# A change to a kernel

A Trainium2 kernel in raw Bass. Each change is traced through the code before it is run; then its result is given, and at the end why.

## The inputs

From the reference program:

~~~python
kernel_name = 'mk_seq_postln_d1_jaxref_r8_00c926'
~~~

The reference program's inputs, by name, type and shape:

~~~text
L0_attn_src: float32 [4, 1024, 128]
L0_attn_ln1_g: float32 [128]
L0_attn_ln1_b: float32 [128]
L0_attn_ln2_g: float32 [128]
L0_attn_ln2_b: float32 [128]
L0_attn_W1: float32 [128, 512]
L0_attn_b1: float32 [512]
L0_attn_W2: float32 [512, 128]
L0_attn_b2: float32 [128]
L0_ffn_w_q: float32 [128, 2048]
L0_ffn_bn_gamma: float32 [2048]
L0_ffn_bn_beta: float32 [2048]
L0_ffn_keys: float32 [8, 32, 2, 128]
L0_ffn_down_embed: float32 [1024, 128]
L0_ffn_up_embed: float32 [1024, 128]
~~~

## The kernel

This version passes the check below. Parts that the changes do not touch are left out, as marked.

~~~python
from contextlib import ExitStack
import concourse.bass as bass
from concourse import mybir
ALU = mybir.AluOpType
ACT = mybir.ActivationFunctionType
AX_X = mybir.AxisListType.X
F32 = mybir.dt.float32
BF16 = mybir.dt.bfloat16
F16 = mybir.dt.float16
P = 128
HEADS = 16
DH = 8
W = 32
WIN = 3 * W
GROUPS = 4
BLOCKS = P // W
VW = 33
FF = 512
FC = FF // P
PK_HEADS = 8
KEYS = 32
TOPK = 8
EXPERTS = KEYS * KEYS
EC = EXPERTS // P
PH = 2 * PK_HEADS
EPS = 1e-5
MASKED = -1e30
FAR = -200.0
SLACK = 2.0 ** -21
TABLES = "natural_log_exp_and_others"
def attention_and_product_keys(nc, x, x_wrapped, ln1_g, ln1_b, ln2_g, ln2_b, w1, b1, w2, b2, w_q, w_qT,
                               gamma, beta, keysT, downT, up, out):
    tokens = x.shape[0]
    NT = tokens // P
    NQ = NT // 4
    TB = 8
    PAIRS = NT // 2
    with ExitStack() as ctx:
        def sb(name, shape, dt=F32):
            return ctx.enter_context(nc.sbuf_tensor(name, shape, dt))
        def sem(name):
            return ctx.enter_context(nc.semaphore(name))
        def two(name, shape, dt=F32):
            return [sb(f"{name}{p}", shape, dt) for p in range(2)]
        def two_sems(name):
            return [sem(f"{name}{p}") for p in range(2)]
        ps = ctx.enter_context(nc.psum_tensor("ps", [P, 8, 512], F32))
        ident = sb("ident", [P, P])
# ... lines 49 to 61 left out
        ln1_g_all = sb("ln1_g_all", [P, P])
        ln1_b_all = sb("ln1_b_all", [P, P])
        ln2_g_all = sb("ln2_g_all", [P, P])
        ln2_b_all = sb("ln2_b_all", [P, P])
        b2_all = sb("b2_all", [P, P])
        b1_col = sb("b1_col", [P, FC])
        w1_sb = sb("w1_sb", [P, FF])
        w2_sb = sb("w2_sb", [P, FC, P])
        wq_sb = sb("wq_sb", [P, PH * P])
        wqT_sb = sb("wqT_sb", [P, PH, P])
        keysT_sb = sb("keysT_sb", [P, PH, KEYS])
        gamma_sb = sb("gamma_sb", [P, PH])
        beta_sb = sb("beta_sb", [P, PH])
        downT_sb = sb("downT_sb", [P, EXPERTS])
        up_sb = sb("up_sb", [P, EC, P])
        xT = sb("xT", [P, W + tokens + W])
        kept = sb("kept", [P, tokens])
        x4 = two("x4", [P, 4, P])
        own_x = two("own_x", [P, P])
        windows = two("windows", [P, GROUPS, P + 2 * W])
        queries = two("queries", [P, BLOCKS, 4, W])
        v_raw = two("v_raw", [WIN, BLOCKS, P])
        v_ones = two("v_ones", [WIN, BLOCKS, GROUPS, VW])
        x_tile = two("x_tile", [P, P])
        row_max = two("row_max", [P, GROUPS * BLOCKS])
        SCORES = GROUPS * BLOCKS * WIN
        arena = sb("arena", [P, 4 * SCORES])
        shifted, probs = ([arena[:, (2 * a + p) * SCORES:(2 * a + p + 1) * SCORES].rearrange("p (k c) -> p k c", c=WIN)
                           for p in range(2)] for a in range(2))
        probsT = [sb(f"probsT{g}", [WIN, BLOCKS, P]) for g in range(GROUPS)]
        rdenom = two("rdenom", [P, 8])
        rdenom_own = two("rdenom_own", [P, 8, 4])
        heads_out = two("heads_out", [P, GROUPS * BLOCKS, W])
        r1_x1 = sb("r1_x1", [P, 4, 4, P])
        r1 = [r1_x1[:, q] for q in range(2)]
        x1 = [r1_x1[:, 2 + q] for q in range(2)]
        x1_b2 = two("x1_b2", [P, 4, P])
        x_lnb = two("x_lnb", [P, 4, P])
        x1T = sb("x1T", [P, 4 * P])
        hidT = sb("hidT", [P, FC, 4 * P])
        r2 = sb("r2", [P, 4, P])
        y2 = sb("y2", [P, 4, P])
        x3 = two("x3", [P, 4, P + 1])
        stats = sb("stats", [P, 12, 6])
        moments = sb("moments", [P, 12, 2])
        var_eps = sb("var_eps", [P, 12])
        rstd = sb("rstd", [P, 12])
        cov = sb("cov", [P, P + 1])
        mean_row = sb("mean_row", [1, P])
        prod = sb("prod", [P, PH, P])
        q_mean = sb("q_mean", [P, PH])
        q_var = sb("q_var", [P, PH])
        q_rstd = sb("q_rstd", [P, PH])
        q_scale = sb("q_scale", [P, PH])
        q_shift = sb("q_shift", [P, PH])
        keys_scaled = sb("keys_scaled", [P, PH, KEYS])
        keys_shifted = sb("keys_shifted", [P, PH, KEYS])
        w_sim = sb("w_sim", [P, PH * KEYS])
# ... lines 120 to 143 left out
        RING = len(weights)
# ... lines 145 to 152 left out
        weights_in = sem("weights_in")
        ident_ready = sem("ident_ready")
        consts_ready = sem("consts_ready")
        band_ready = sem("band_ready")
        band_spread = sem("band_spread")
        mask_ready = sem("mask_ready")
        x4_in = two_sems("x4_in")
        a_transposed = sem("a_transposed")
        a_copied = sem("a_copied")
        v_in = two_sems("v_in")
        x_in = two_sems("x_in")
        operands_ready = sem("operands_ready")
        windows_ready = sem("windows_ready")
        v_ready = sem("v_ready")
# ... lines 167 to 194 left out
        x3T_done = sem("x3T_done")
        x3T_copied = sem("x3T_copied")
# ... lines 197 to 200 left out
        c_var = sem("c_var")
        c_pe = sem("c_pe")
        c_dve = sem("c_dve")
# ... lines 204 to 236 left out
        N_WEIGHTS = 15
        block = ctx.enter_context(nc.Block())
        def need(eng, s, n):
            if not isinstance(n, int) or n > 0:
                eng.wait_ge(s, n)
        def hold(eng):
            eng.sem_inc(seq, 1)
        def over_pairs(eng, n, body):
            body(0, True, False)
            with eng.Fori(1, n - 1) as i:
                body(i, False, False)
            body(n - 1, False, True)
        def bcast(ap, dim, n):
            wide = ap.unsqueeze(dim)
            return wide.broadcast_to([n if d == dim else size for d, size in enumerate(wide.shape)])
        def stretch(ap, n):
            return ap.broadcast_to(list(ap.shape[:-1]) + [n])
        def tok(t, n=P):
            return bass.ds(t * P, n)
        @block.sync
        def _(sp):
            for q in range(2):
                sp.dma_start(x4[q][:], x[q * 512:(q + 1) * 512, :].rearrange("(a p) d -> p a d", p=P)).then_inc(x4_in[q], 16)
            row = lambda v: v.rearrange("(a d) -> a d", a=1).broadcast_to([P, P])
            for dst, src in (
                (ln1_g_all[:], row(ln1_g)), (ln1_b_all[:], row(ln1_b)), (ln2_g_all[:], row(ln2_g)),
                (ln2_b_all[:], row(ln2_b)), (b2_all[:], row(b2)),
                (b1_col[:], b1), (w1_sb[:], w1), (w2_sb[:], w2.rearrange("(c p) d -> p c d", p=P)),
                (wq_sb[:], w_q), (wqT_sb[:], w_qT), (keysT_sb[:], keysT), (gamma_sb[:], gamma), (beta_sb[:], beta),
                (downT_sb[:], downT), (up_sb[:], up.rearrange("(c p) d -> p c d", p=P)),
            ):
                sp.dma_start(dst, src).then_inc(weights_in, 16)
            with sp.Fori(1, NQ // 2) as i:
                for q in range(2):
                    sp.wait_ge(a_transposed, 2 * i + q - 1)
                    sp.dma_start(x4[q][:], x[bass.ds((2 * i + q) * 512, 512), :].rearrange("(a p) d -> p a d", p=P)
                                 ).then_inc(x4_in[q], 16)
            def b1_loads(i, first, last):
                for p in range(2):
                    t = 2 * i + p
                    need(sp, v_ready, t - 1)
                    for b in range(BLOCKS):
                        sp.dma_start(v_raw[p][:, b, :], x_wrapped[bass.ds(t * P + b * W, WIN), :]).then_inc(v_in[p], 16)
                    need(sp, r1_done, t - 1)
                    sp.dma_start(x_tile[p][:], x[tok(t), :]).then_inc(x_in[p], 16)
            over_pairs(sp, PAIRS, b1_loads)
            def b2_loads(i, first, last):
                for q in range(2):
                    n = 2 * i + q
                    if first:
                        sp.wait_ge(a_transposed, NQ)
                    need(sp, xlnb_ready, n - 1)
                    sp.dma_start(x4[q][:], x[bass.ds(n * 512, 512), :].rearrange("(a p) d -> p a d", p=P)
                                 ).then_inc(x4_in[q], 16)
            over_pairs(sp, NQ // 2, b2_loads)
            def stores(i, first, last):
                for p in range(2):
                    t = 2 * i + p
                    sp.wait_ge(out_ready, t + 1)
                    sp.dma_start(out[tok(t), :], out_tile[p][:]).then_inc(stored[p], 16)
            over_pairs(sp, PAIRS, stores)
            for p in range(2):
                sp.wait_ge(stored[p], 16 * PAIRS + 16)
        @block.gpsimd
        def _(pool):
# ... lines 302 to 309 left out
            nc.gpsimd.memset(band[:], 0.0)
            nc.gpsimd.memset(ident[:], 0.0).then_inc(ident_ready, 1)
            pool.wait_ge(ident_ready, 1)
            nc.gpsimd.affine_select(out=ident[:], in_=ident[:], compare_op=ALU.not_equal, fill=1.0, base=0,
# ... lines 314 to 319 left out
            pool.wait_ge(consts_ready, 6)
            pool.wait_ge(a_copied, NQ)
            def b1_operands(i, first, last):
                for p in range(2):
                    t = 2 * i + p
                    need(pool, scores_done, GROUPS * (t - 1))
                    hold(pool)
                    nc.gpsimd.tensor_copy(own_x[p][:], xT[:, bass.ds(t * P + W, P)]).then_inc(operands_ready, 1)
                    pool.wait_ge(operands_ready, 5 * t + 1)
                    hold(pool)
                    own = own_x[p][:].rearrange("p (b j) -> p b j", b=BLOCKS)
                    for h in range(4):
                        nc.gpsimd.tensor_scalar(queries[p][:, :, h, :], own, head_in_group[:, h:h + 1], None,
                                                ALU.mult).then_inc(operands_ready, 1)
                    need(pool, v_in[p], 16 * BLOCKS * (i + 1))
                    need(pool, pv_done, GROUPS * (t - 1))
# ... lines 336 to 338 left out
            over_pairs(pool, PAIRS, b1_operands)
            pool.wait_ge(weights_in, 16 * N_WEIGHTS)
            def rsqrt(k, lo, hi):
                pool.wait_ge(var_done, k + 1)
                hold(pool)
                nc.gpsimd.tensor_tensor(rstd[:, 4 * lo:4 * hi], var_eps[:, 4 * lo:4 * hi], minus_half[:, 4 * lo:4 * hi],
                                        ALU.pow).then_inc(rstd_done, 1)
            def x_and_bias(n, i, q):
                pool.wait_ge(x4_in[q], 16 * (NQ // 2) + 16 * (i + 1))
                need(pool, r3_done, n - 1)
                hold(pool)
                nc.gpsimd.tensor_tensor(x_lnb[q][:], x4[q][:], bcast(ln2_b_all[:], 1, 4), ALU.add
                                        ).then_inc(xlnb_ready, 1)
            def x1_and_bias(n, q):
                pool.wait_ge(x1_done, n + 1)
                need(pool, r2_done, n - 1)
                hold(pool)
                nc.gpsimd.tensor_tensor(x1_b2[q][:], x1[q], bcast(b2_all[:], 1, 4), ALU.add
                                        ).then_inc(x1b2_done, 1)
# ... lines 358 to 360 left out
            x1_and_bias(0, 0)
            def b2_pool(i, first, last):
                for q in range(2):
                    n = 2 * i + q
                    rsqrt(2 * n + 2, 2 if last else 1, 2 if first and q == 0 else 3)
                    rsqrt(2 * n + 3, 0, 1)
                    if not (last and q == 1):
                        x1_and_bias(n + 1, 1 - q)
                        x_and_bias(n + 1, i + q, 1 - q)
            over_pairs(pool, NQ // 2, b2_pool)
            rsqrt(2 * NQ + 2, 2, 3)
            pool.wait_ge(c_dve, 5)
            hold(pool)
            nc.gpsimd.tensor_tensor(q_rstd[:], q_var[:], minus_half[:, 0:PH], ALU.pow).then_inc(c_pool, 1)
            pool.wait_ge(x3T_copied, NQ)
            def stage_x(t, p):
                need(pool, sim_done, t - 1)
                hold(pool)
                nc.gpsimd.tensor_copy(xT_tile[p][:], xT[:, tok(t)]).then_inc(xT_staged, 1)
            def split(t, p):
# ... lines 381 to 385 left out
                hold(pool)
                nc.gpsimd.tensor_scalar(sim_rel[:], sim_rel[:], FAR, None, ALU.max).then_inc(part_step, 1)
                pool.wait_ge(part_step, 3 * t + 2)
                need(pool, partsT_done, t)
# ... lines 390 to 394 left out
                hold(pool)
                nc.gpsimd.tensor_tensor(view[:, :, 1], rel, view[:, :, 0], ALU.subtract).then_inc(parts_done, 1)
            def candidates(t, p):
                nc.gpsimd.tensor_tensor(top_rel[:], top[p][:], stretch(top[p][:, :, 0:1], TOPK), ALU.subtract
                                        ).then_inc(top_step, 1)
                pool.wait_ge(top_step, t + 1)
                need(pool, best_done, t)
                hold(pool)
                nc.gpsimd.tensor_tensor(cand, bcast(top_rel[:, 0:PK_HEADS, :], 3, TOPK),
                                        bcast(top_rel[:, PK_HEADS:PH, :], 2, TOPK), ALU.add).then_inc(cand_ready, 1)
            def normaliser(t, p):
                pool.wait_ge(bestexp_done, t + 1)
                hold(pool)
                e = best_exp[p]
                nc.gpsimd.tensor_tensor(half_sums[:], e[:, :, 0:4], e[:, :, 4:8], ALU.add).then_inc(z_step, 1)
                pool.wait_ge(z_step, 2 * t + 1)
                hold(pool)
# ... lines 412 to 414 left out
                hold(pool)
                nc.gpsimd.tensor_tensor(z[:], quarter_sums[:, :, 0], quarter_sums[:, :, 1], ALU.add).then_inc(z_done, 1)
                pool.wait_ge(lnz_done, t + 1)
                need(pool, gridexp_done, PK_HEADS * (t - 1))
                hold(pool)
                nc.gpsimd.tensor_scalar(minus_lnz[p][:], ln_z[:], -1.0, None, ALU.mult).then_inc(minus_lnz_done, 1)
                nc.gpsimd.tensor_scalar(last_arg[:], best[p][:, :, TOPK - 1], 1.0 + SLACK, -SLACK, ALU.mult, ALU.add
                                        ).then_inc(minus_lnz_done, 1)
                pool.wait_ge(minus_lnz_done, 2 * t + 2)
                hold(pool)
                nc.gpsimd.tensor_tensor(last_arg[:], last_arg[:], minus_lnz[p][:], ALU.add).then_inc(args_done, 1)
            stage_x(0, 0)
            stage_x(1, 1)
# ... lines 428 to 431 left out
            candidates(1, 1)
            def d_pool(i, first, last):
                for p in range(2):
                    t = 2 * i + p
# ... lines 436 to 447 left out
            pool.wait_ge(d_var, NT)
            hold(pool)
            nc.gpsimd.tensor_tensor(rstd4[:], var4[:], minus_half[:, 0:1], ALU.pow).then_inc(d_rstd, 1)
        @block.tensor
        def _(pe):
            pe.wait_ge(ident_ready, 2)
            def a_transpose(i, first, last):
                for q in range(2):
                    n = 2 * i + q
                    pe.wait_ge(x4_in[q], 16 * (i + 1))
                    need(pe, a_copied, n - 1)
                    for a in range(4):
                        mm = nc.tensor.transpose(ps[:, q, a * P:(a + 1) * P], x4[q][:, a, :], ident[:])
                    mm.then_inc(a_transposed, 1)
            over_pairs(pe, NQ // 2, a_transpose)
            pe.wait_ge(consts_ready, 6)
            pe.wait_ge(band_ready, 2)
            nc.tensor.matmul(ps[:, 2, 0:WIN], spread4[:], band[:], start=True, stop=True).then_inc(band_spread, 1)
            pe.wait_ge(mask_ready, 3)
            def scores(t, p, half, mask_at):
                groups = (2 * half, 2 * half + 1)
                if half == 0:
                    pe.wait_ge(operands_ready, 5 * (t + 1))
                    pe.wait_ge(windows_ready, t + 1)
                    if isinstance(t, int) and t == 0:
                        pe.wait_ge(a_copied, NQ)
                need(pe, shift_done, 2 * (t - 1) + half + 1)
                for g in groups:
                    nc.tensor.matmul(ps[:, g, 0:BLOCKS * WIN], ident_bf[:], mask[:, mask_at], start=True, stop=False,
                                     skip_group_check=True)
                for b in range(BLOCKS):
                    for g in groups:
                        mm = nc.tensor.matmul(ps[:, g, b * WIN:(b + 1) * WIN], queries[p][:, b],
                                              windows[p][:, g, b * W:b * W + WIN], start=False, stop=True,
                                              skip_group_check=True)
                        if b == BLOCKS - 1:
                            mm.then_inc(scores_done, 1)
            def probs_transpose(t, p, half):
                pe.wait_ge(exp_done, 2 * t + half + 1)
                if half == 0:
                    need(pe, r1_done, t - 1)
                for g in (2 * half, 2 * half + 1):
                    need(pe, pt_copied, GROUPS * t + g - 1)
                    for b in range(BLOCKS):
                        mm = nc.tensor.transpose(ps[0:WIN, 4 + g % 2, b * P:(b + 1) * P],
                                                 probs[p][:, g * BLOCKS + b, :], ident[:])
                    mm.then_inc(pt_done, 1)
            def values(t, p, half):
                if half == 0:
                    pe.wait_ge(v_ready, t + 1)
                need(pe, norm_done, 2 * (t - 1) + half + 1)
                for g in (2 * half, 2 * half + 1):
                    pe.wait_ge(pt_copied, GROUPS * t + g + 1)
                    for b in range(BLOCKS):
                        k = (g % 2) * BLOCKS + b
                        mm = nc.tensor.matmul(ps[:, 6 + half, k * VW:(k + 1) * VW], probsT[g][:, b, :],
                                              v_ones[p][:, b, g, :], start=True, stop=True)
                    mm.then_inc(pv_done, 1)
            def attn_out(t, p, copied):
                pe.wait_ge(norm_done, 2 * t + 2)
                pe.wait_ge(pt_copied, copied)
                view = heads_out[p][:].rearrange("p (g b) c -> p b g c", g=GROUPS)
                for b in range(BLOCKS):
                    mm = nc.tensor.matmul(ps[32 * b:32 * b + 32, 4, 0:P], fold4[:], view[:, b], start=True, stop=True)
                mm.then_inc(attn_done, 1)
            def mask_of(r):
                return bass.ds(r * BLOCKS * WIN, BLOCKS * WIN)
            def b1_tile(t, p, r_next, first, last):
                more = not (last and p == 1)
                probs_transpose(t, p, 0)
                if more:
                    scores(t + 1, 1 - p, 0, mask_of(r_next))
                probs_transpose(t, p, 1)
                values(t, p, 0)
                if not (first and p == 0):
                    attn_out(t - 1, 1 - p, GROUPS * t + 3)
                if more:
                    scores(t + 1, 1 - p, 1, mask_of(r_next))
                values(t, p, 1)
            for half in range(2):
                scores(0, 0, half, mask_of(0))
            BP = TB // 2
# ... lines 530 to 550 left out
            def feed_forward(n, q):
                pe.wait_ge(x1_done, n + 1)
                need(pe, x1T_copied, n)
                for a in range(4):
                    mm = nc.tensor.transpose(ps[:, 0, a * P:(a + 1) * P], x1[q][:, a, :], ident[:])
                mm.then_inc(x1T_done, 1)
                pe.wait_ge(x1T_copied, n + 1)
                for c in range(FC):
# ... lines 559 to 563 left out
                for a in range(4):
                    for c in range(FC):
                        mm = nc.tensor.matmul(ps[:, 3, a * P:(a + 1) * P], hidT[:, c, a * P:(a + 1) * P],
                                              w2_sb[:, c, :], start=(c == 0), stop=(c == FC - 1))
                mm.then_inc(ff2_done, 1)
            def result_products(n, q):
                pe.wait_ge(x3_done, n + 1)
                need(pe, x3T_copied, n)
                for a in range(4):
                    mm = nc.tensor.transpose(ps[:, 4, a * P:(a + 1) * P], x3[q][:, a, 0:P], ident[:])
                mm.then_inc(x3T_done, 1)
                for a in range(4):
                    mm = nc.tensor.matmul(ps[:, 5, 0:P + 1], x3[q][:, a, 0:P], x3[q][:, a, :], start=False, stop=True,
                                          skip_group_check=True)
                mm.then_inc(gram_done, 1)
            feed_forward(0, 0)
            def b2_pe(i, first, last):
                for q in range(2):
                    if not (last and q == 1):
                        feed_forward(2 * i + q + 1, 1 - q)
                    if not (first and q == 0):
                        result_products(2 * i + q - 1, 1 - q)
            over_pairs(pe, NQ // 2, b2_pe)
            result_products(NQ - 1, 1)
            pe.wait_ge(c_dve, 1)
            nc.tensor.matmul(ps[0:1, 6, 0:P], cov[:, P:P + 1], ident[:], start=True, stop=True).then_inc(c_pe, 1)
            pe.wait_ge(c_dve, 2)
            nc.tensor.matmul(ps[:, 7, 0:P], mean_row[:], mean_row[:], start=True, stop=True).then_inc(c_pe, 1)
            pe.wait_ge(c_dve, 3)
            pe.wait_ge(x3T_copied, NQ)
            for k in range(PH):
                mm = nc.tensor.matmul(ps[:, k // 3, (k % 3) * (P + 1):(k % 3 + 1) * (P + 1)],
                                      wq_sb[:, k * P:(k + 1) * P], cov[:], start=True, stop=True)
            mm.then_inc(c_pe, 1)
            pe.wait_ge(c_dve, 8)
            for k in range(PH):
                nc.tensor.matmul(ps[:, 6, k * KEYS:(k + 1) * KEYS], wqT_sb[:, k, :], keys_scaled[:, k, :],
                                 start=True, stop=True)
            nc.tensor.matmul(ps[:, 7, :], ones[:], keys_shifted[:].rearrange("p a k -> p (a k)"), start=True, stop=True
                             ).then_inc(c_pe, 1)
            pe.wait_ge(c_dve, 10)
            def down(t, p, sims=0):
                for half in range(2):
                    if p == 1:
                        pe.wait_ge(gelu_done, 2 * t + half - 1)
                    elif half == 0:
                        need(pe, res_done, t)
                    else:
                        pe.wait_ge(partsT_copied, t + 2)
                        pe.wait_ge(sim_copied, sims)
                    for c in range(4 * half, 4 * half + 4):
                        mm = nc.tensor.matmul(ps[:, 6 + half, (c % 4) * P:(c % 4 + 1) * P],
                                              downT_sb[:, c * P:(c + 1) * P], xT[:, tok(t)], start=True, stop=True)
                    mm.then_inc(down_done, 1)
            def similarities(t, p):
                pe.wait_ge(xT_staged, t + 1)
                need(pe, partsT_copied, t)
                nc.tensor.matmul(ps[:, 7, :], xT_tile[p][:], w_sim[:], start=True, stop=True).then_inc(sim_done, 1)
            def parts_transpose(t, p):
                pe.wait_ge(parts_done, t + 1)
                pe.wait_ge(sim_copied, t + 1)
                if p == 0:
                    need(pe, gelu_done, 2 * t)
                bank = ps[:, 7, :].bitcast(F16)
                for h in range(PK_HEADS):
                    mm = nc.tensor.transpose(bank[:, h * P:(h + 1) * P], parts[:, h].rearrange("p a k -> p (a k)"),
                                             ident_h[:])
                mm.then_inc(partsT_done, 1)
            def grid(t, p, h):
                if h == 0:
                    pe.wait_ge(partsT_copied, t + 1)
                need(pe, gridexp_done, PK_HEADS * t + h - 1)
                for half in range(2):
                    mm = nc.tensor.matmul(ps[:, 2 * (h % 2) + half, :], partsT[p][:, h, :],
                                          spread_keys[:, half * 512:(half + 1) * 512], start=True, stop=True)
                mm.then_inc(grid_done, 1)
            def sum_heads(t, h):
                pe.wait_ge(weighed, PK_HEADS * t + h + 1)
                if h == 0:
                    need(pe, gated_done, t)
                for c in range(EC):
                    mm = nc.tensor.matmul(ps[:, 4 + c // 4, (c % 4) * P:(c % 4 + 1) * P],
                                          weights[h % RING][:, c * P:(c + 1) * P], ident[:], is_transpose=True,
                                          start=(h == 0 and c % 4 == 0), stop=(h == PK_HEADS - 1),
                                          skip_group_check=True)
                mm.then_inc(summed, 1)
            def up_projection(t, gelus):
                pe.wait_ge(gated_done, t + 1)
                pe.wait_ge(gelu_done, gelus)
                for c in range(EC):
                    mm = nc.tensor.matmul(ps[:, 6, 0:P], gated[:, c, :], up_sb[:, c, :], start=(c == 0),
                                          stop=(c == EC - 1))
                mm.then_inc(up_done, 1)
# ... lines 657 to 697 left out
            def copy(out_ap, in_ap):
                return nc.scalar.activation(out_ap, in_ap, ACT.Copy)
            def a_copy(i, first, last):
                for q in range(2):
                    n = 2 * i + q
                    a.wait_ge(a_transposed, n + 1)
                    copy(xT[:, bass.ds(W + n * 512, 512)], ps[:, q, :]).then_inc(a_copied, 1)
            over_pairs(a, NQ // 2, a_copy)
            def exps(t, p):
                for half in range(2):
                    a.wait_ge(shift_done, 2 * t + half + 1)
                    need(a, pt_done, GROUPS * (t - 2) + 2 * half + 2)
                    s = slice(8 * half, 8 * half + 8)
                    nc.scalar.activation(probs[p][:, s, :], shifted[p][:, s, :], ACT.Exp).then_inc(exp_done, 1)
            def probs_copy(t):
                for g in range(GROUPS):
                    a.wait_ge(pt_done, GROUPS * t + g + 1)
                    need(a, pv_done, GROUPS * (t - 1) + g + 1)
                    copy(probsT[g][:].rearrange("p b i -> p (b i)"), ps[0:WIN, 4 + g % 2, :]).then_inc(pt_copied, 1)
            exps(0, 0)
            def b1_act(i, first, last):
                for p in range(2):
                    probs_copy(2 * i + p)
                    if not (last and p == 1):
                        exps(2 * i + p + 1, 1 - p)
            over_pairs(a, PAIRS, b1_act)
            a.wait_ge(weights_in, 16 * N_WEIGHTS)
            def hidden(n):
                a.wait_ge(x1T_done, n + 1)
                need(a, ff1_done, FC * n)
                copy(x1T[:], ps[:, 0, :]).then_inc(x1T_copied, 1)
                need(a, ff2_done, n)
                for c in range(FC):
                    a.wait_ge(ff1_done, FC * n + c + 1)
                    nc.scalar.activation(hidT[:, c, :], ps[:, 1 + c % 2, :], ACT.Relu, bias=b1_col[:, c:c + 1]
                                         ).then_inc(relu_done, 1)
            def stage(n, q):
                a.wait_ge(r1_done, 4 * n + 4)
                need(a, x1_done, n - 1)
                copy(r1[q].rearrange("p a d -> p (a d)"), kept[:, bass.ds(n * 512, 512)]).then_inc(r1_staged, 1)
            def results(n, q):
                a.wait_ge(x3_done, n + 1)
                copy(kept[:, bass.ds(n * 512, 512)].rearrange("p (a d) -> p a d", a=4), x3[q][:, :, 0:P]
                     ).then_inc(x3_kept, 1)
                a.wait_ge(x3T_done, n + 1)
                copy(xT[:, bass.ds(n * 512, 512)], ps[:, 4, :]).then_inc(x3T_copied, 1)
# ... lines 744 to 746 left out
            def b2_act(i, first, last):
                for q in range(2):
                    n = 2 * i + q
                    if not last:
                        stage(n + 2, q)
                    if not (last and q == 1):
                        hidden(n + 1)
                    if not (first and q == 0):
                        results(n - 1, 1 - q)
            over_pairs(a, NQ // 2, b2_act)
            results(NQ - 1, 1)
            def gelus(t, p):
                need(a, gated_done, t - 1)
                for half in range(2):
                    a.wait_ge(down_done, 2 * t + half + 1)
                    nc.scalar.activation(act[p][:, half * 512:(half + 1) * 512], ps[:, 6 + half, :],
                                         ACT.Gelu_apprx_tanh).then_inc(gelu_done, 1)
            def best_exps(t, p):
                a.wait_ge(best_done, t + 1)
                nc.scalar.activation(best_exp[p][:], best[p][:], ACT.Exp).then_inc(bestexp_done, 1)
            def log_z(t):
                a.wait_ge(z_done, t + 1)
                nc.scalar.activation(ln_z[:], z[:], ACT.Ln).then_inc(lnz_done, 1)
            def thresholds(t, p):
                a.wait_ge(args_done, t + 1)
                need(a, weighed, PK_HEADS * (t - 1))
                nc.scalar.activation(threshold[p][:], last_arg[:], ACT.Exp).then_inc(threshold_done, 1)
            def parts_copy(t, p):
                a.wait_ge(partsT_done, t + 1)
                copy(partsT[p][:].rearrange("p h i -> p (h i)"), ps[:, 7, :].bitcast(F16)).then_inc(partsT_copied, 1)
            def grid_exp(t, p, h):
                a.wait_ge(grid_done, PK_HEADS * t + h + 1)
                need(a, weighed, PK_HEADS * (t - 1) + h + 1)
                nc.scalar.activation(expgrid[h], ps[:, 2 * (h % 2):2 * (h % 2) + 2, :].rearrange("p a b -> p (a b)"),
                                     ACT.Exp, bias=minus_lnz[p][:, h:h + 1]).then_inc(gridexp_done, 1)
# ... lines 782 to 816 left out
        def _(v):
            V = nc.vector
# ... lines 819 to 844 left out
            def shift(t, p, half):
                at = 8 * half
                sc = ps[:, 2 * half:2 * half + 2, 0:BLOCKS * WIN].rearrange("p a (b c) -> p a b c", c=WIN)
                mx = row_max[p][:, at:at + 8]
                v.wait_ge(scores_done, GROUPS * t + 2 * half + 2)
                V.tensor_reduce(mx.rearrange("p (a b) -> p a b", a=2), sc, AX_X, ALU.max).then_inc(max_done, 1)
                v.wait_ge(max_done, 2 * t + half + 1)
                need(v, exp_done, 2 * (t - 2) + half + 1)
                V.tensor_tensor(shifted[p][:, at:at + 8, :].rearrange("p (a b) c -> p a b c", a=2), sc,
                                bcast(mx.rearrange("p (a b) -> p a b", a=2), 3, WIN), ALU.subtract
                                ).then_inc(shift_done, 1)
# ... lines 856 to 869 left out
            def residual(t, i, p):
                v.wait_ge(attn_done, t + 1)
                v.wait_ge(x_in[p], 16 * (i + 1))
                V.tensor_tensor(kept[:, tok(t)], ps[:, 4, 0:P], x_tile[p][:], ALU.add).then_inc(r1_done, 1)
            def group_windows(t, p):
                need(v, scores_done, GROUPS * (t - 1))
                V.tensor_tensor(windows[p][:], bcast(xT[:, tok(t, P + 2 * W)], 1, GROUPS),
                                bcast(quadrant[:], 2, P + 2 * W), ALU.mult).then_inc(windows_ready, 1)
# ... lines 878 to 898 left out
            def ln_stats(norm, src):
                for a in range(4):
                    last = V.bn_stats(stats[:, 4 * norm + a, :], src[:, a, :])
                return last
            def ln_moments(k, lo, hi):
                v.wait_ge(stat_step, 2 * k + 1)
                hold(v)
                for j in range(4 * lo, 4 * hi):
                    last = V.bn_aggr(moments[:, j, :], stats[:, j, :])
                last.then_inc(stat_step, 1)
                v.wait_ge(stat_step, 2 * k + 2)
                V.tensor_scalar(var_eps[:, 4 * lo:4 * hi], moments[:, 4 * lo:4 * hi, 1], EPS, None, ALU.add
                                ).then_inc(var_done, 1)
            def ln_apply(norm, src, dst, done):
                for a in range(4):
                    j = 4 * norm + a
                    last = V.tensor_scalar(dst[:, a, :], src[:, a, :], moments[:, j, 0:1], rstd[:, j:j + 1],
                                           ALU.subtract, ALU.mult)
                last.then_inc(done, 1)
            def ln1_stats(n, q):
                v.wait_ge(r1_staged, n + 1)
                return ln_stats(1, r1[q])
            def ln1_apply(n, q):
                ln_apply(1, r1[q], y2, ln_step)
                v.wait_ge(ln_step, 2 * n + 1)
                V.tensor_tensor(y2[:], y2[:], bcast(ln1_g_all[:], 1, 4), ALU.mult).then_inc(ln_step, 1)
                v.wait_ge(ln_step, 2 * n + 2)
                need(v, x1b2_done, n - 1)
                need(v, x1T_done, n - 1)
                V.tensor_tensor(x1[q], y2[:], bcast(ln1_b_all[:], 1, 4), ALU.add).then_inc(x1_done, 1)
            def ln2_stats(n, q):
                v.wait_ge(ff2_done, n + 1)
                v.wait_ge(x1b2_done, n + 1)
                V.tensor_tensor(r2[:], ps[:, 3, :].rearrange("p (a d) -> p a d", a=4), x1_b2[q][:], ALU.add
                                ).then_inc(r2_done, 1)
                v.wait_ge(r2_done, n + 1)
                return ln_stats(0, r2)
            def ln2_apply(n, q):
                ln_apply(0, r2, r2, r2_normed)
                v.wait_ge(r2_normed, n + 1)
                V.tensor_tensor(r2[:], r2[:], bcast(ln2_g_all[:], 1, 4), ALU.mult).then_inc(r2_scaled, 1)
                v.wait_ge(r2_scaled, n + 1)
                v.wait_ge(xlnb_ready, n + 1)
                V.tensor_tensor(r3, r2[:], x_lnb[q][:], ALU.add).then_inc(r3_done, 1)
            def ln3_stats(n):
                v.wait_ge(r3_done, n + 1)
                return ln_stats(2, r3)
            def ln3_apply(n, q):
                need(v, gram_done, n - 1)
                need(v, x3_kept, n - 1)
                ln_apply(2, r3, x3[q][:, :, 0:P], x3_done)
            for n in range(2):
# ... lines 951 to 953 left out
                ln1_apply(n, n)
            def b2_dve(i, first, last):
                for q in range(2):
                    n = 2 * i + q
# ... lines 958 to 973 left out
            over_pairs(v, NQ // 2, b2_dve)
            ln3_stats(NQ - 1).then_inc(stat_step, 1)
            ln_moments(2 * NQ + 2, 2, 3)
            v.wait_ge(rstd_done, 2 * NQ + 3)
            ln3_apply(NQ - 1, 1)
            v.wait_ge(gram_done, NQ)
            V.tensor_scalar(cov[:], ps[:, 5, 0:P + 1], 1.0 / tokens, None, ALU.mult).then_inc(c_dve, 1)
            v.wait_ge(c_pe, 1)
            V.tensor_copy(mean_row[:], ps[0:1, 6, 0:P]).then_inc(c_dve, 1)
            v.wait_ge(c_pe, 2)
            V.scalar_tensor_tensor(cov[:, 0:P], ps[:, 7, 0:P], -1.0, cov[:, 0:P], ALU.mult, ALU.add).then_inc(c_dve, 1)
            v.wait_ge(c_pe, 3)
            for b in range(6):
                n = min(3, PH - 3 * b)
                z3 = ps[:, b, 0:n * (P + 1)].rearrange("p (k c) -> p k c", c=P + 1)
                V.tensor_tensor(prod[:, 3 * b:3 * b + n, :], z3[:, :, 0:P], wqT_sb[:, 3 * b:3 * b + n, :], ALU.mult)
                last = V.tensor_copy(q_mean[:, 3 * b:3 * b + n], z3[:, :, P])
            last.then_inc(c_dve, 1)
            v.wait_ge(c_dve, 4)
            V.tensor_reduce(q_var[:], prod[:], AX_X, ALU.add).then_inc(c_var, 1)
            v.wait_ge(c_var, 1)
            V.tensor_scalar(q_var[:], q_var[:], EPS, None, ALU.add).then_inc(c_dve, 1)
            v.wait_ge(c_pool, 1)
            V.tensor_tensor(q_scale[:], q_rstd[:], gamma_sb[:], ALU.mult).then_inc(c_var, 1)
            v.wait_ge(c_var, 2)
            V.tensor_tensor(q_shift[:], q_mean[:], q_scale[:], ALU.mult).then_inc(c_var, 1)
            v.wait_ge(c_var, 3)
            V.tensor_tensor(q_shift[:], beta_sb[:], q_shift[:], ALU.subtract).then_inc(c_dve, 1)
            v.wait_ge(c_dve, 6)
            V.tensor_tensor(keys_scaled[:], keysT_sb[:], bcast(q_scale[:], 2, KEYS), ALU.mult).then_inc(c_dve, 1)
            V.tensor_tensor(keys_shifted[:], keysT_sb[:], bcast(q_shift[:], 2, KEYS), ALU.mult).then_inc(c_dve, 1)
            v.wait_ge(c_pe, 4)
            V.tensor_copy(w_sim[:], ps[:, 6, :]).then_inc(c_dve, 1)
            V.tensor_copy(c_sim[:], ps[:, 7, :]).then_inc(c_dve, 1)
            v.wait_ge(c_dve, 10)
            def top_keys(t, p):
                v.wait_ge(sim_done, t + 1)
                need(v, part_step, 3 * (t - 2) + 1)
                V.tensor_tensor(sim[p][:].rearrange("p a k -> p (a k)"), ps[:, 7, :], c_sim[:], ALU.add
                                ).then_inc(sim_copied, 1)
                v.wait_ge(sim_copied, t + 1)
                hold(v)
                for k in range(PH):
                    last = V.max(top[p][:, k, :], sim[p][:, k, :])
                last.then_inc(top_done, 1)
            def top_pairs(t, p):
                v.wait_ge(cand_ready, t + 1)
                hold(v)
                for h in range(PK_HEADS):
                    last = V.max(best[p][:, h, :], cand[:, h].rearrange("p a b -> p (a b)"))
                last.then_inc(best_done, 1)
            def weigh(t, p, h):
                v.wait_ge(gridexp_done, PK_HEADS * t + h + 1)
                need(v, summed, PK_HEADS * t + h + 1 - RING)
                if h == 0:
                    v.wait_ge(threshold_done, t + 1)
                V.scalar_tensor_tensor(weights[h % RING], expgrid[h], threshold[p][:, h:h + 1], expgrid[h],
                                       ALU.is_ge, ALU.mult).then_inc(weighed, 1)
            def gate(t, p):
                v.wait_ge(summed, PK_HEADS * (t + 1))
                v.wait_ge(gelu_done, 2 * t + 2)
                need(v, up_done, t)
                V.tensor_tensor(gated.rearrange("p c i -> p (c i)"), ps[:, 4:6, :].rearrange("p a b -> p (a b)"),
                                act[p], ALU.mult).then_inc(gated_done, 1)
            def last_moments(t):
                v.wait_ge(up_done, t + 1)
                V.tensor_tensor(res4[:], ps[:, 6, 0:P], kept[:, tok(t)], ALU.add).then_inc(res_done, 1)
                v.wait_ge(res_done, t + 1)
                V.bn_stats(stats4[:], res4[:]).then_inc(d_step, 1)
                v.wait_ge(d_step, 2 * t + 1)
                hold(v)
                V.bn_aggr(mom4[:], stats4[:]).then_inc(d_step, 1)
                v.wait_ge(d_step, 2 * t + 2)
                V.tensor_scalar(var4[:], mom4[:, 1:2], EPS, None, ALU.add).then_inc(d_var, 1)
            def last_norm(t, i, p):
                v.wait_ge(d_rstd, t + 1)
                v.wait_ge(stored[p], 16 * i + 16)
                V.tensor_scalar(out_tile[p][:], res4[:], mom4[:, 0:1], rstd4[:], ALU.subtract, ALU.mult
                                ).then_inc(out_ready, 1)
# ... lines 1053 to 1083 left out
_OUT = ((4, 1024, 128), "float32")
def kernel(**inputs):
# ... lines 1086 to 1104 left out
    args = [nc.dram_tensor(k, v.shape, mybir.dt.from_np(v.dtype), kind="ExternalInput").ap() for k, v in arrays.items()]
    out = nc.dram_tensor("out", (4096, 128), F32, kind="ExternalOutput").ap()
# ... lines 1107 to 1110 left out
~~~

## The check

Each version is built for the chip and then run in the instruction-level simulator with its race detector on. The run must end, and the outputs must be finite and agree with the reference within bounds. A version can fail by a data race, a semaphore race, a deadlock, NaN or inf, wrong values, a read of memory that it has not written, or a refusal by the build. The simulator fills memory that was never written with NaN and refuses most reads of bytes that still belong to an earlier tile.

## Change 1, to the kernel above

~~~diff
--- before.py
+++ after.py
@@ -76,7 +76,6 @@
         up_sb = sb("up_sb", [P, EC, P])
         xT = sb("xT", [P, W + tokens + W])
         kept = sb("kept", [P, tokens])
-        x4 = two("x4", [P, 4, P])
         own_x = two("own_x", [P, P])
         windows = two("windows", [P, GROUPS, P + 2 * W])
         queries = two("queries", [P, BLOCKS, 4, W])
@@ -92,6 +91,8 @@
         rdenom = two("rdenom", [P, 8])
         rdenom_own = two("rdenom_own", [P, 8, 4])
         heads_out = two("heads_out", [P, GROUPS * BLOCKS, W])
+        x_all = arena[:, 0:tokens].rearrange("p (n a d) -> p n a d", a=4, d=P)
+        x4 = two("x4", [P, 4, P])
         r1_x1 = sb("r1_x1", [P, 4, 4, P])
         r1 = [r1_x1[:, q] for q in range(2)]
         x1 = [r1_x1[:, 2 + q] for q in range(2)]
@@ -106,10 +107,10 @@
         moments = sb("moments", [P, 12, 2])
         var_eps = sb("var_eps", [P, 12])
         rstd = sb("rstd", [P, 12])
-        cov = sb("cov", [P, P + 1])
-        mean_row = sb("mean_row", [1, P])
+        second_moment = sb("second_moment", [P, P + 1])
         prod = sb("prod", [P, PH, P])
         q_mean = sb("q_mean", [P, PH])
+        q_mean2 = sb("q_mean2", [P, PH])
         q_var = sb("q_var", [P, PH])
         q_rstd = sb("q_rstd", [P, PH])
         q_scale = sb("q_scale", [P, PH])
@@ -157,6 +158,7 @@
         band_spread = sem("band_spread")
         mask_ready = sem("mask_ready")
         x4_in = two_sems("x4_in")
+        x_all_in = [sem(f"x_all_in{n}") for n in range(NQ)]
         a_transposed = sem("a_transposed")
         a_copied = sem("a_copied")
         v_in = two_sems("v_in")
@@ -255,22 +257,19 @@
             return bass.ds(t * P, n)
         @block.sync
         def _(sp):
-            for q in range(2):
-                sp.dma_start(x4[q][:], x[q * 512:(q + 1) * 512, :].rearrange("(a p) d -> p a d", p=P)).then_inc(x4_in[q], 16)
-            row = lambda v: v.rearrange("(a d) -> a d", a=1).broadcast_to([P, P])
-            for dst, src in (
-                (ln1_g_all[:], row(ln1_g)), (ln1_b_all[:], row(ln1_b)), (ln2_g_all[:], row(ln2_g)),
-                (ln2_b_all[:], row(ln2_b)), (b2_all[:], row(b2)),
-                (b1_col[:], b1), (w1_sb[:], w1), (w2_sb[:], w2.rearrange("(c p) d -> p c d", p=P)),
-                (wq_sb[:], w_q), (wqT_sb[:], w_qT), (keysT_sb[:], keysT), (gamma_sb[:], gamma), (beta_sb[:], beta),
-                (downT_sb[:], downT), (up_sb[:], up.rearrange("(c p) d -> p c d", p=P)),
-            ):
-                sp.dma_start(dst, src).then_inc(weights_in, 16)
-            with sp.Fori(1, NQ // 2) as i:
-                for q in range(2):
-                    sp.wait_ge(a_transposed, 2 * i + q - 1)
-                    sp.dma_start(x4[q][:], x[bass.ds((2 * i + q) * 512, 512), :].rearrange("(a p) d -> p a d", p=P)
-                                 ).then_inc(x4_in[q], 16)
+            for n in range(NQ):
+                sp.dma_start(x_all[:, n], x[n * 512:(n + 1) * 512, :].rearrange("(a p) d -> p a d", p=P)
+                             ).then_inc(x_all_in[n], 16)
+            def load_weights():
+                row = lambda v: v.rearrange("(a d) -> a d", a=1).broadcast_to([P, P])
+                for dst, src in (
+                    (ln1_g_all[:], row(ln1_g)), (ln1_b_all[:], row(ln1_b)), (ln2_g_all[:], row(ln2_g)),
+                    (ln2_b_all[:], row(ln2_b)), (b2_all[:], row(b2)),
+                    (b1_col[:], b1), (w1_sb[:], w1), (w2_sb[:], w2.rearrange("(c p) d -> p c d", p=P)),
+                    (wq_sb[:], w_q), (wqT_sb[:], w_qT), (keysT_sb[:], keysT), (gamma_sb[:], gamma), (beta_sb[:], beta),
+                    (downT_sb[:], downT), (up_sb[:], up.rearrange("(c p) d -> p c d", p=P)),
+                ):
+                    sp.dma_start(dst, src).then_inc(weights_in, 16)
             def b1_loads(i, first, last):
                 for p in range(2):
                     t = 2 * i + p
@@ -279,12 +278,12 @@
                         sp.dma_start(v_raw[p][:, b, :], x_wrapped[bass.ds(t * P + b * W, WIN), :]).then_inc(v_in[p], 16)
                     need(sp, r1_done, t - 1)
                     sp.dma_start(x_tile[p][:], x[tok(t), :]).then_inc(x_in[p], 16)
+                if first:
+                    load_weights()
             over_pairs(sp, PAIRS, b1_loads)
             def b2_loads(i, first, last):
                 for q in range(2):
                     n = 2 * i + q
-                    if first:
-                        sp.wait_ge(a_transposed, NQ)
                     need(sp, xlnb_ready, n - 1)
                     sp.dma_start(x4[q][:], x[bass.ds(n * 512, 512), :].rearrange("(a p) d -> p a d", p=P)
                                  ).then_inc(x4_in[q], 16)
@@ -344,7 +343,7 @@
                 nc.gpsimd.tensor_tensor(rstd[:, 4 * lo:4 * hi], var_eps[:, 4 * lo:4 * hi], minus_half[:, 4 * lo:4 * hi],
                                         ALU.pow).then_inc(rstd_done, 1)
             def x_and_bias(n, i, q):
-                pool.wait_ge(x4_in[q], 16 * (NQ // 2) + 16 * (i + 1))
+                pool.wait_ge(x4_in[q], 16 * (i + 1))
                 need(pool, r3_done, n - 1)
                 hold(pool)
                 nc.gpsimd.tensor_tensor(x_lnb[q][:], x4[q][:], bcast(ln2_b_all[:], 1, 4), ALU.add
@@ -369,7 +368,7 @@
                         x_and_bias(n + 1, i + q, 1 - q)
             over_pairs(pool, NQ // 2, b2_pool)
             rsqrt(2 * NQ + 2, 2, 3)
-            pool.wait_ge(c_dve, 5)
+            pool.wait_ge(c_dve, 3)
             hold(pool)
             nc.gpsimd.tensor_tensor(q_rstd[:], q_var[:], minus_half[:, 0:PH], ALU.pow).then_inc(c_pool, 1)
             pool.wait_ge(x3T_copied, NQ)
@@ -451,18 +450,19 @@
         @block.tensor
         def _(pe):
             pe.wait_ge(ident_ready, 2)
-            def a_transpose(i, first, last):
-                for q in range(2):
-                    n = 2 * i + q
-                    pe.wait_ge(x4_in[q], 16 * (i + 1))
-                    need(pe, a_copied, n - 1)
-                    for a in range(4):
-                        mm = nc.tensor.transpose(ps[:, q, a * P:(a + 1) * P], x4[q][:, a, :], ident[:])
-                    mm.then_inc(a_transposed, 1)
-            over_pairs(pe, NQ // 2, a_transpose)
+            def a_transpose(n):
+                pe.wait_ge(x_all_in[n], 16)
+                need(pe, a_copied, n - 1)
+                for a in range(4):
+                    mm = nc.tensor.transpose(ps[:, n % 2, a * P:(a + 1) * P], x_all[:, n, a, :], ident[:])
+                mm.then_inc(a_transposed, 1)
+            for n in range(NQ // 2):
+                a_transpose(n)
             pe.wait_ge(consts_ready, 6)
             pe.wait_ge(band_ready, 2)
             nc.tensor.matmul(ps[:, 2, 0:WIN], spread4[:], band[:], start=True, stop=True).then_inc(band_spread, 1)
+            for n in range(NQ // 2, NQ):
+                a_transpose(n)
             pe.wait_ge(mask_ready, 3)
             def scores(t, p, half, mask_at):
                 groups = (2 * half, 2 * half + 1)
@@ -586,22 +586,17 @@
             over_pairs(pe, NQ // 2, b2_pe)
             result_products(NQ - 1, 1)
             pe.wait_ge(c_dve, 1)
-            nc.tensor.matmul(ps[0:1, 6, 0:P], cov[:, P:P + 1], ident[:], start=True, stop=True).then_inc(c_pe, 1)
-            pe.wait_ge(c_dve, 2)
-            nc.tensor.matmul(ps[:, 7, 0:P], mean_row[:], mean_row[:], start=True, stop=True).then_inc(c_pe, 1)
-            pe.wait_ge(c_dve, 3)
-            pe.wait_ge(x3T_copied, NQ)
             for k in range(PH):
                 mm = nc.tensor.matmul(ps[:, k // 3, (k % 3) * (P + 1):(k % 3 + 1) * (P + 1)],
-                                      wq_sb[:, k * P:(k + 1) * P], cov[:], start=True, stop=True)
+                                      wq_sb[:, k * P:(k + 1) * P], second_moment[:], start=True, stop=True)
             mm.then_inc(c_pe, 1)
-            pe.wait_ge(c_dve, 8)
+            pe.wait_ge(c_dve, 6)
             for k in range(PH):
                 nc.tensor.matmul(ps[:, 6, k * KEYS:(k + 1) * KEYS], wqT_sb[:, k, :], keys_scaled[:, k, :],
                                  start=True, stop=True)
             nc.tensor.matmul(ps[:, 7, :], ones[:], keys_shifted[:].rearrange("p a k -> p (a k)"), start=True, stop=True
                              ).then_inc(c_pe, 1)
-            pe.wait_ge(c_dve, 10)
+            pe.wait_ge(c_dve, 8)
             def down(t, p, sims=0):
                 for half in range(2):
                     if p == 1:
@@ -977,35 +972,34 @@
             v.wait_ge(rstd_done, 2 * NQ + 3)
             ln3_apply(NQ - 1, 1)
             v.wait_ge(gram_done, NQ)
-            V.tensor_scalar(cov[:], ps[:, 5, 0:P + 1], 1.0 / tokens, None, ALU.mult).then_inc(c_dve, 1)
+            V.tensor_scalar(second_moment[:], ps[:, 5, 0:P + 1], 1.0 / tokens, None, ALU.mult).then_inc(c_dve, 1)
             v.wait_ge(c_pe, 1)
-            V.tensor_copy(mean_row[:], ps[0:1, 6, 0:P]).then_inc(c_dve, 1)
-            v.wait_ge(c_pe, 2)
-            V.scalar_tensor_tensor(cov[:, 0:P], ps[:, 7, 0:P], -1.0, cov[:, 0:P], ALU.mult, ALU.add).then_inc(c_dve, 1)
-            v.wait_ge(c_pe, 3)
             for b in range(6):
                 n = min(3, PH - 3 * b)
                 z3 = ps[:, b, 0:n * (P + 1)].rearrange("p (k c) -> p k c", c=P + 1)
                 V.tensor_tensor(prod[:, 3 * b:3 * b + n, :], z3[:, :, 0:P], wqT_sb[:, 3 * b:3 * b + n, :], ALU.mult)
                 last = V.tensor_copy(q_mean[:, 3 * b:3 * b + n], z3[:, :, P])
             last.then_inc(c_dve, 1)
-            v.wait_ge(c_dve, 4)
+            v.wait_ge(c_dve, 2)
+            V.tensor_tensor(q_mean2[:], q_mean[:], q_mean[:], ALU.mult)
             V.tensor_reduce(q_var[:], prod[:], AX_X, ALU.add).then_inc(c_var, 1)
             v.wait_ge(c_var, 1)
-            V.tensor_scalar(q_var[:], q_var[:], EPS, None, ALU.add).then_inc(c_dve, 1)
+            V.tensor_tensor(q_var[:], q_var[:], q_mean2[:], ALU.subtract).then_inc(c_var, 1)
+            v.wait_ge(c_var, 2)
+            V.tensor_scalar(q_var[:], q_var[:], 0.0, EPS, ALU.max, ALU.add).then_inc(c_dve, 1)
             v.wait_ge(c_pool, 1)
             V.tensor_tensor(q_scale[:], q_rstd[:], gamma_sb[:], ALU.mult).then_inc(c_var, 1)
-            v.wait_ge(c_var, 2)
+            v.wait_ge(c_var, 3)
             V.tensor_tensor(q_shift[:], q_mean[:], q_scale[:], ALU.mult).then_inc(c_var, 1)
-            v.wait_ge(c_var, 3)
+            v.wait_ge(c_var, 4)
             V.tensor_tensor(q_shift[:], beta_sb[:], q_shift[:], ALU.subtract).then_inc(c_dve, 1)
-            v.wait_ge(c_dve, 6)
+            v.wait_ge(c_dve, 4)
             V.tensor_tensor(keys_scaled[:], keysT_sb[:], bcast(q_scale[:], 2, KEYS), ALU.mult).then_inc(c_dve, 1)
             V.tensor_tensor(keys_shifted[:], keysT_sb[:], bcast(q_shift[:], 2, KEYS), ALU.mult).then_inc(c_dve, 1)
-            v.wait_ge(c_pe, 4)
+            v.wait_ge(c_pe, 2)
             V.tensor_copy(w_sim[:], ps[:, 6, :]).then_inc(c_dve, 1)
             V.tensor_copy(c_sim[:], ps[:, 7, :]).then_inc(c_dve, 1)
-            v.wait_ge(c_dve, 10)
+            v.wait_ge(c_dve, 8)
             def top_keys(t, p):
                 v.wait_ge(sim_done, t + 1)
                 need(v, part_step, 3 * (t - 2) + 1)
~~~

### Trace

1. The diff, hunk by hunk:
   - `x4` moves below `heads_out`. A new view `x_all` is laid over `arena[:, 0:tokens]`.
   - `cov` becomes `second_moment`, `mean_row` goes, and `q_mean2` [P, 16] is added.
   - Eight semaphores `x_all_in` are added.
   - SP: eight loads go into `x_all`. The weight loads move after the first trip of `b1_loads`. `b2_loads` drops `a_transposed`.
   - Pool: the `x4_in` threshold in `x_and_bias` and the `c_dve` threshold before `q_rstd` change.
   - PE phase A: reads `x_all`, is unrolled, and has the band matmul (bank 2) in its middle.
   - PE statistics phase: two matmuls (banks 6, 7) go, with the waits `c_dve` 2 and 3 and `x3T_copied` NQ. The remaining thresholds are renumbered.
   - DVE statistics phase: E[q²] − mean² replaces the centred covariance. `c_var`, `c_pe` and `c_dve` are renumbered.

2. Shape of `x_all`. tokens = 4096, so NT = 32, NQ = 8, PAIRS = 16. SCORES = 4·4·96 = 1536 and the arena has 6144 columns. `x_all` takes 4096 = 8·4·128, inside the arena. `x_all[:, n]` is [P, 4, 128], as is the source rearranged by "(a p) d -> p a d". Space changes by −512 + 64 bytes per partition, a shrink.

3. Does the arena's next user overwrite `x_all` while PE reads it? `shifted[0]` covers columns 0–1535 (n = 0..2), `shifted[1]` 1536–3071, and `probs[0]` starts at 3072 (n = 6, 7). The first write is `shift(0, 0, 0)`, after `v.wait_ge(scores_done, ...)` with value 2. `scores(0, ...)` executes `pe.wait_ge(a_copied, NQ)`. The eighth copy waits for `a_transposed` 8, so all reads of `x_all` are over. `probs` comes later through `shift_done`. Setup lines that might use the arena are left out. On the printed lines this closes.

4. Phase A counts. n = 0 and 1: `need(pe, a_copied, n - 1)` waits for nothing. n = 2 writes bank 0 after `a_copied` 1, n = 3 writes bank 1 after 2, n = 7 writes bank 1 after 6. ACT reads `ps[:, q, :]` with n = 2i + q, which matches `n % 2`. Each chunk has its own semaphore and waits for 16, the full DMA count.

5. Can the band matmul in the middle deadlock? It waits for `consts_ready` 6 and `band_ready` 2 after four transposes. ACT's copies of those four need nothing from it. Pool's printed `consts_ready` wait comes before its `a_copied` wait. Some producers are left out, and no printed line makes them depend on the last four transposes. Bank 2 is separate from banks 0 and 1, and `mask_ready` 3 still precedes `scores`, which reuses bank 2.

6. `x4` in phase B2. Loads n = 0 and 1 go into buffers that phase A no longer touches. n = 2 waits for `xlnb_ready` 1, so `x_lnb` has consumed n = 0. In `x_and_bias(n + 1, i + q, 1 - q)`, the first trip with q = 0 waits for `x4_in[1]` 16, and q = 1 waits for `x4_in[0]` 32. The old 16·(NQ // 2) = 64 was phase A's four loads per buffer, now gone. The last call, n + 1 = 7 with i = 3, waits for 64 on buffer 1, its fourth load. Consistent.

7. Weight loads. In `first`, t = 0 and 1 give `need` arguments −1 and 0, so SP reaches `load_weights()` without blocking. Fifteen loads give 16·15, which Pool and ACT wait for as before. The destinations are not arena views.

8. Counters of the statistics phase. `c_dve`: `second_moment` 1, `q_mean` 2, `q_var` 3, `q_shift` 4, `keys_scaled` 5, `keys_shifted` 6, `w_sim` 7, `c_sim` 8. The waits are PE 1, DVE 2, Pool 3, DVE 4, PE 6, and both 8. `c_pe`: 1 after the PH matmuls, 2 after the keys, and DVE waits for 1 and 2. `c_var`: reduce 1, subtract 2, scale 3, shift 4, with waits 1 to 4. All reachable.

9. Is `q_mean2` complete before the subtract? It has no increment, but the reduce behind it on the DVE queue increments `c_var`. The Trainium skill's PSUM page calls the VectorE queue strict FIFO, and its VectorE page says that a semaphore or one intervening DVE op removes the stale same-engine read. Both stand here.

10. Arithmetic. `z3[..., 0:P]` is wqᵀ·E[xxᵀ]. Multiplied by `wqT_sb` and summed it gives E[q²], and column P gives the mean. The difference is the variance, clamped at 0 before EPS. The inputs are layer-normed rows in fp32, so no large cancellation is evident. The result agrees algebraically with the old one.

11. Removed PE waits: which banks do the PH matmuls write, and who last read them? Destination `ps[:, k // 3, ...]`: k = 0..2 bank 0, k = 3..5 bank 1, 6..8 bank 2, 9..11 bank 3, 12..14 bank 4, 15 bank 5.
   - Bank 0: `x1T_copied` was waited in the last `feed_forward`.
   - Banks 1 and 2: the ReLU output `hidT` feeds the ff2 matmuls. The exact wait is in left-out lines.
   - Bank 3: DVE reads it for `r2`, earlier on the queue that raises `c_dve` 1.
   - Bank 5: DVE reads it in the instruction that raises `c_dve` 1.
   - Bank 4: followed next.

12. Bank 4. `result_products(7, 1)` waits `need(pe, x3T_copied, n)` with n = 7, transposes into `ps[:, 4, ...]`, raises `x3T_done` to 8, runs the Gram matmuls and raises `gram_done` to 8. ACT's `results(7, 1)` waits for `x3T_done` 8, then reads bank 4 in `copy(xT[:, bass.ds(n * 512, 512)], ps[:, 4, :])` and raises `x3T_copied` to 8.

13. Does anything order that ACT read before the matmul k = 12 in bank 4? PE now has only `pe.wait_ge(c_dve, 1)`. DVE raises it after `rstd_done`, `ln3_apply(NQ - 1, 1)` (whose waits are `gram_done` 6 and `x3_kept` 6) and `gram_done` 8. None needs `x3T_copied` 8 or any ACT increment after it. The Pool `rsqrt` behind `rstd_done` waits only for `var_done`. Before the change, `pe.wait_ge(x3T_copied, NQ)` stood exactly here. The last ACT read and PE's writes to bank 4, columns 0–386, are therefore unordered.

14. Is it the same bank and partitions? Yes: all 128 partitions, overlapping columns 0–386 of the 512 read. The Trainium skill's PSUM page says that a TensorE write and a ScalarE read of one bank and quadrant at once are a collision, which the hardware does not arbitrate. ACT also performs a 512-column copy into `kept` before this one, so its read may lag.

15. A second effect of the same removal: `down` reads `xT[:, tok(t)]` on PE, which formerly inherited the wait. `c_dve` 8 does not imply it, since Pool raises `c_pool` before its own `x3T_copied` wait. For tile 0 earlier copies cover the data, so this is minor.

16. Weighing. Phase A, the `x4` reuse and the counters hold on the printed lines. The missing order between ACT's eighth read of bank 4 and PE's k = 12..14 matmuls exists on every schedule as an absent edge. It is met before any output is produced. The forecast is a data race on PSUM bank 4.

Verdict before the run: it fails with a data race (chance of passing: 5 in 100).

### Result

The version failed with a data race.

~~~text
PsumBankConflict: PSUM bank conflict (core 0): PE WRITE(ps) and the earlier Activation READ(ps) both use PSUM bank 4, partitions 0-31, and nothing orders them: the earlier instruction is Activation instruction #264 and engine PE is only synchronized with Activation instructions through #262.
Prior Instruction I-3466 : ACT Activation wait:S[x3T_done]>=8 out=[dt.float32@xT_set+3584:[[4160, 128], [1, 512]]] in=[dt.float32@ps_set+2048:[[4096, 128], [1, 512]], 0, 1, 0] func=ActivationFunctionType.Copy  update:S[x3T_copied]++1
Current Instruction I-2195 :  PE Matmult out=[dt.float32@ps_set+2048:[[4096, 128], [1, 129]]] in=[dt.float32@second_moment_set:[[129, 128], [1, 129]], dt.float32@wq_sb_set+1536:[[2048, 128], [1, 128]]] start_tensor_calc=True stop_tensor_calc=True tile_size=(128, 128) tile_position=(0, 0) 
~~~

## Trying a fix

Step 13 found this fault. I-3466 is ACT's copy of `ps[:, 4, :]` after `x3T_done` 8, in `results(NQ - 1, 1)`. I-2195, with weights at 1536 = 12·128, is PE's k = 12 matmul. The deleted `pe.wait_ge(x3T_copied, NQ)` ordered them.

~~~diff
--- before.py
+++ after.py
@@ -587,4 +587,5 @@
             result_products(NQ - 1, 1)
             pe.wait_ge(c_dve, 1)
+            pe.wait_ge(x3T_copied, NQ)
             for k in range(PH):
                 mm = nc.tensor.matmul(ps[:, k // 3, (k % 3) * (P + 1):(k % 3 + 1) * (P + 1)],
~~~

`x3T_copied` reaches 8 only when ACT's last read of bank 4 is complete, so k = 12 to 14 follow it, and `down` gets its order on `xT` again. ACT's last copy needs `x3_done` 8 and `x3T_done` 8, neither of which depends on the statistics matmuls, so the wait cannot deadlock. The remaining risks are a hidden fault in left-out arena or setup lines, and the rounding of E[q²] minus the squared mean. Chance of passing: 91 in 100.

The patched version passed the check.

The run confirms that the restored wait cures the reported fault and that no other fault shows in the check; the patched version was not run on a chip. Placed before k = 0, the wait also holds back k = 0 to 11, which write banks 0 to 3 and do not need it for bank 4. That gives up their possible overlap with ACT's last copy. For `down` the wait restores nothing that was lost. The last copy into `xT` feeds only tiles 28 to 31. `down(28, 0)` waits for `res_done` 28, which comes only after `similarities` has waited for `xT_staged`, and Pool raises `xT_staged` after its own wait for `x3T_copied` `NQ`.

## Why change 1 failed

The rule, on the Trainium skill's PSUM page, is that two engines need an order on a bank and quadrant, whichever columns they touch. The old kernel had it from the removed wait, which stood between the covariance step and the `PH` matmuls. A chip can be harmed too: by the same page an overlap raises `PSUM_COLLISION` and corrupts reads. How often the two would overlap is not run.

The trace in hindsight. Steps 12 and 13 decided it, and both hold. Columns 0–386 recount as 3 · 129. Step 5 (missing producers), step 3 (setup lines) and step 11 for banks 1 and 2 rested on left-out lines. The patched version adds only one wait and passes, which settles those doubts for the check, except that step 11's banks 1 and 2 now also stand behind the restored wait. The pass also bears out the phase A counts, the renumbered counters and, within the check's bounds, the arithmetic of step 10. Step 15 rightly calls its effect minor: the order of `down` on `xT` held without the removed wait, through `res_done` and `xT_staged`.

To carry over. When a rewrite deletes a block of matmuls together with its waits, list for each bank that the remaining matmuls write the last access, read or write, by each other engine, and check that a surviving wait still implies that this access has finished.
